# Reordering of the next chunk's first key and value products and their ScalarE evacuations in the cross-attention chunk pipeline

A Trainium2 kernel in raw Bass, reviewed for correctness before it was run.

## The reference

~~~python
import numpy as np
import jax
import jax.numpy as jnp
def _softmax(x, axis=-1):
    return jax.nn.softmax(x, axis=axis)
def _gelu(x):
    return jax.nn.gelu(x, approximate=True)
def _silu(x):
    return jax.nn.silu(x)
def _sigmoid(x):
    return jax.nn.sigmoid(x)
def _layernorm(x, axis=-1, eps=1e-05):
    m = jnp.mean(x, axis=axis, keepdims=True)
    v = jnp.var(x, axis=axis, keepdims=True)
    return (x - m) / jnp.sqrt(v + eps)
def _scatter_add(tgt, idx, src, axis=0):
    return tgt.at[idx].add(src)
def _segment_sum(src, seg, n):
    return jax.ops.segment_sum(src, seg, n)
kernel_name = 'mk_perceiver_d1_seqx_r2_b2b66c'
def setup_inputs(seed: int=0):
    np.random.seed(seed)
    _w = jnp.asarray
    def _rec_inputs():
        import jax
        import jax.numpy as jnp
        _rk = jax.random.key(seed)
        x = -0.0002928 + 1 * jax.random.normal(jax.random.fold_in(_rk, 1), (1, 256, 512), jnp.float32)
        _lenS = 256 - jax.random.randint(jax.random.fold_in(_rk, 7), (1,), 0, max(1, 256 // 4) + 1, jnp.int32)
        _lenS2 = 25088 - jax.random.randint(jax.random.fold_in(_rk, 8), (1,), 0, max(1, 25088 // 4) + 1, jnp.int32)
        _ctx_1024P = jax.random.normal(jax.random.fold_in(_rk, 11), (1, 16, 512), jnp.float32)
        _ctx_1024c = jax.random.dirichlet(jax.random.fold_in(_rk, 511), 0.3 * jnp.ones((16,), jnp.float32), (1, 25088))
        _ctx_1024t = jnp.einsum('bsk,bkd->bsd', _ctx_1024c, _ctx_1024P)
        _ctx_1024t = _ctx_1024t * jax.lax.rsqrt(jnp.mean(jnp.square(_ctx_1024t)) + 1e-12) * 0.953939
        ctx_1024 = -1.39393e-06 + 0.999914 * (_ctx_1024t + 0.3 * jax.random.normal(jax.random.fold_in(_rk, 611), (1, 25088, 512), jnp.float32))
        return (x, ctx_1024)
    x, ctx_1024 = _rec_inputs()
    def _L0_xattn_setup():
        import jax, jax.numpy as jnp
        import numpy as np
        EMBED_DIM = 512
        NUM_HEADS = 16
        HEAD_DIM = EMBED_DIM // NUM_HEADS
        key = jax.random.key(seed)
        ks = jax.random.split(key, 7)
        B, S, E = (2, 1024, EMBED_DIM)
        bound = float(np.sqrt(6.0 / (E + E)))
        mkw = lambda k: jax.random.uniform(k, (E, E), jnp.float32, -bound, bound)
        return {'query': jax.random.normal(ks[0], (B, S, E), jnp.float32), 'key': jax.random.normal(ks[1], (B, S, E), jnp.float32), 'value': jax.random.normal(ks[2], (B, S, E), jnp.float32), 'Wq': mkw(ks[3]), 'Wk': mkw(ks[4]), 'Wv': mkw(ks[5]), 'Wo': mkw(ks[6])}
    _L0_xattn_all = _L0_xattn_setup()
    _L0_xattn_in = {k: v for k, v in _L0_xattn_all.items() if k in ('Wq', 'Wk', 'Wv', 'Wo')}
    del _L0_xattn_all
    def _L0_attn_setup():
        import jax, jax.numpy as jnp
        import numpy as np
        D_MODEL = 512
        D_QK = 512
        NUM_HEADS = 16
        HEAD_DIM = D_QK // NUM_HEADS
        V_DIM = D_MODEL // NUM_HEADS
        B, S = (2, 1024)
        key = jax.random.key(seed)
        ks = jax.random.split(key, 9)
        sc = 0.02
        return {'x': jax.random.normal(ks[0], (B, S, D_MODEL), dtype=jnp.float32), 'Wqk': jax.random.normal(ks[1], (D_MODEL, 2 * D_QK), dtype=jnp.float32) * sc, 'bqk': jax.random.normal(ks[2], (2 * D_QK,), dtype=jnp.float32) * sc, 'Wv': jax.random.normal(ks[3], (D_MODEL, D_MODEL), dtype=jnp.float32) * sc, 'bv': jax.random.normal(ks[4], (D_MODEL,), dtype=jnp.float32) * sc, 'Wn': jax.random.normal(ks[5], (D_MODEL, NUM_HEADS), dtype=jnp.float32) * sc, 'bn': jax.random.normal(ks[6], (NUM_HEADS,), dtype=jnp.float32) * sc, 'Wo': jax.random.normal(ks[7], (D_MODEL, D_MODEL), dtype=jnp.float32) * sc, 'bo': jax.random.normal(ks[8], (D_MODEL,), dtype=jnp.float32) * sc}
    _L0_attn_all = _L0_attn_setup()
    _L0_attn_in = {k: v for k, v in _L0_attn_all.items() if k in ('Wqk', 'bqk', 'Wv', 'bv', 'Wn', 'bn', 'Wo', 'bo')}
    del _L0_attn_all
    def _L0_ffn_setup():
        import jax, jax.numpy as jnp
        import numpy as np
        D_IN, D_HID = (512, 2048)
        def _ternary(key, shape):
            return jax.random.randint(key, shape, -1, 2).astype(jnp.float32)
        def _tlin(x, w, s):
            return jnp.einsum('bsi,oi->bso', x, w) * s
        key = jax.random.key(seed)
        ks = jax.random.split(key, 12)
        inv = lambda fan: 1.0 / np.sqrt(fan).astype(np.float32)
        return {'x': jax.random.normal(ks[0], (4, 1024, D_IN), dtype=jnp.float32), 'w1_w': _ternary(ks[1], (D_HID, D_IN)), 'w1_s': jax.random.uniform(ks[2], (D_HID,), dtype=jnp.float32) * inv(D_IN), 'w2_w': _ternary(ks[3], (D_HID, D_IN)), 'w2_s': jax.random.uniform(ks[4], (D_HID,), dtype=jnp.float32) * inv(D_IN), 'h1_w': _ternary(ks[5], (D_HID, D_HID)), 'h1_s': jax.random.uniform(ks[6], (D_HID,), dtype=jnp.float32) * inv(D_HID), 'h2_w': _ternary(ks[7], (D_HID, D_HID)), 'h2_s': jax.random.uniform(ks[8], (D_HID,), dtype=jnp.float32) * inv(D_HID), 'w3_w': _ternary(ks[9], (D_IN, D_HID)), 'w3_s': jax.random.uniform(ks[10], (D_IN,), dtype=jnp.float32) * inv(D_HID)}
    _L0_ffn_all = _L0_ffn_setup()
    _L0_ffn_in = {k: v for k, v in _L0_ffn_all.items() if k in ('w1_w', 'w1_s', 'w2_w', 'w2_s', 'h1_w', 'h1_s', 'h2_w', 'h2_s', 'w3_w', 'w3_s')}
    del _L0_ffn_all
    return {'x': x, 'ctx_1024': ctx_1024, 'L0_xattn_Wq': _L0_xattn_in['Wq'], 'L0_xattn_Wk': _L0_xattn_in['Wk'], 'L0_xattn_Wv': _L0_xattn_in['Wv'], 'L0_xattn_Wo': _L0_xattn_in['Wo'], 'L0_attn_Wqk': _L0_attn_in['Wqk'], 'L0_attn_bqk': _L0_attn_in['bqk'], 'L0_attn_Wv': _L0_attn_in['Wv'], 'L0_attn_bv': _L0_attn_in['bv'], 'L0_attn_Wn': _L0_attn_in['Wn'], 'L0_attn_bn': _L0_attn_in['bn'], 'L0_attn_Wo': _L0_attn_in['Wo'], 'L0_attn_bo': _L0_attn_in['bo'], 'L0_ffn_w1_w': _L0_ffn_in['w1_w'], 'L0_ffn_w1_s': _L0_ffn_in['w1_s'], 'L0_ffn_w2_w': _L0_ffn_in['w2_w'], 'L0_ffn_w2_s': _L0_ffn_in['w2_s'], 'L0_ffn_h1_w': _L0_ffn_in['h1_w'], 'L0_ffn_h1_s': _L0_ffn_in['h1_s'], 'L0_ffn_h2_w': _L0_ffn_in['h2_w'], 'L0_ffn_h2_s': _L0_ffn_in['h2_s'], 'L0_ffn_w3_w': _L0_ffn_in['w3_w'], 'L0_ffn_w3_s': _L0_ffn_in['w3_s']}
def reference(x, ctx_1024, L0_xattn_Wq, L0_xattn_Wk, L0_xattn_Wv, L0_xattn_Wo, L0_attn_Wqk, L0_attn_bqk, L0_attn_Wv, L0_attn_bv, L0_attn_Wn, L0_attn_bn, L0_attn_Wo, L0_attn_bo, L0_ffn_w1_w, L0_ffn_w1_s, L0_ffn_w2_w, L0_ffn_w2_s, L0_ffn_h1_w, L0_ffn_h1_s, L0_ffn_h2_w, L0_ffn_h2_s, L0_ffn_w3_w, L0_ffn_w3_s):
    import jax
    import jax.numpy as jnp
    def _L0_xattn_ref(query, key, value, Wq, Wk, Wv, Wo):
        import jax, jax.numpy as jnp
        import numpy as np
        EMBED_DIM = 512
        NUM_HEADS = 16
        HEAD_DIM = EMBED_DIM // NUM_HEADS
        B, L, E = query.shape
        H, D = (NUM_HEADS, HEAD_DIM)
        scale = D ** (-0.5)
        q = (query @ Wq.T).reshape(B, L, H, D) * scale
        k = (key @ Wk.T).reshape(B, -1, H, D)
        v = (value @ Wv.T).reshape(B, -1, H, D)
        scores = jax.nn.sigmoid(jnp.einsum('blhd,bshd->bhls', q, k))
        o = jnp.einsum('bhls,bshd->blhd', scores, v).reshape(B, L, E)
        return o @ Wo.T
    def _L0_attn_ref(x, Wqk, bqk, Wv, bv, Wn, bn, Wo, bo):
        import jax, jax.numpy as jnp
        import numpy as np
        D_MODEL = 512
        D_QK = 512
        NUM_HEADS = 16
        HEAD_DIM = D_QK // NUM_HEADS
        V_DIM = D_MODEL // NUM_HEADS
        B, S = (2, 1024)
        b, s, _ = x.shape
        qk = x @ Wqk + bqk
        v = x @ Wv + bv
        n = x @ Wn + bn
        qk = qk.reshape(b, s, 2, NUM_HEADS, HEAD_DIM)
        q, k = (qk[:, :, 0], qk[:, :, 1])
        v = v.reshape(b, s, NUM_HEADS, V_DIM)
        scores = jnp.einsum('bthd,bshd->bhts', q, k)
        mask = jnp.tril(jnp.ones((s, s), dtype=scores.dtype))
        n_exp = jnp.exp(jnp.transpose(n, (0, 2, 1)))
        attn = scores * mask / n_exp[:, :, :, None]
        ctx = jnp.einsum('bhts,bshd->bthd', attn, v)
        ctx = ctx.reshape(b, s, D_MODEL)
        return ctx @ Wo + bo
    def _L0_ffn_ref(x, w1_w, w1_s, w2_w, w2_s, h1_w, h1_s, h2_w, h2_s, w3_w, w3_s):
        import jax, jax.numpy as jnp
        import numpy as np
        D_IN, D_HID = (512, 2048)
        def _ternary(key, shape):
            return jax.random.randint(key, shape, -1, 2).astype(jnp.float32)
        def _tlin(x, w, s):
            return jnp.einsum('bsi,oi->bso', x, w) * s
        h = jax.nn.silu(_tlin(x, w1_w, w1_s)) * _tlin(x, w2_w, w2_s)
        h = jax.nn.gelu(_tlin(h, h1_w, h1_s), approximate=False)
        h = jax.nn.gelu(_tlin(h, h2_w, h2_s), approximate=False)
        return _tlin(h, w3_w, w3_s)
    x = x + _L0_xattn_ref(_layernorm(x, axis=-1), ctx_1024, ctx_1024, L0_xattn_Wq, L0_xattn_Wk, L0_xattn_Wv, L0_xattn_Wo)
    x = x + _L0_attn_ref(_layernorm(x, axis=-1), L0_attn_Wqk, L0_attn_bqk, L0_attn_Wv, L0_attn_bv, L0_attn_Wn, L0_attn_bn, L0_attn_Wo, L0_attn_bo)
    x = x + _L0_ffn_ref(_layernorm(x, axis=-1), L0_ffn_w1_w, L0_ffn_w1_s, L0_ffn_w2_w, L0_ffn_w2_s, L0_ffn_h1_w, L0_ffn_h1_s, L0_ffn_h2_w, L0_ffn_h2_s, L0_ffn_w3_w, L0_ffn_w3_s)
    return x
_drawn_inputs = setup_inputs
def setup_inputs(seed=0):
    import zlib
    import numpy as np
    out = dict(_drawn_inputs(seed))
    spreads = {}
    factors = {}
    for name, (base, spread) in spreads.items():
        noise = np.random.default_rng([zlib.crc32(name.encode()), seed]).standard_normal(out[name].shape)
        drawn = base * np.exp(spread * noise) if base else spread * noise
        out[name] = jnp.asarray(drawn.astype(out[name].dtype))
    for name, factor in factors.items():
        out[name] = (out[name] * factor).astype(out[name].dtype)
    return out
~~~

## The kernel before

This version passed the check below.

Parts that the change does not touch are left out, as marked.

~~~python
from contextlib import ExitStack
import numpy as np
import concourse.bass as bass
from concourse import mybir
F32 = mybir.dt.float32
F32R = mybir.dt.float32r
I32 = mybir.dt.int32
BF16 = mybir.dt.bfloat16
ALU = mybir.AluOpType
ACT = mybir.ActivationFunctionType
P = 128
L = 256
E = 512
S = 25088
H = 16
D = E // H
HID = 2048
KE = E // P
KH = HID // P
LT = L // P
HG = P // D
G = H // HG
CH = 512
NC = S // CH
TC = CH // P
HE = E // 2
HS = CH // 2
EPS = 1e-5
UNIT = KH * P
assert NC * CH == S and G == TC == KE
def f32(ap):
    return ap.bitcast(F32)
# ... lines 33 to 68 left out
def cross_attention(nc, x, ctxT, wqT, wkT, wvT, woT, wqk, wv, bv, wo, w_all, biases, keep):
    ident, x1, qst, next_weights = keep["ident"], keep["x1"], keep["rows"][0], keep["weights"][1]
    with ExitStack() as stack:
        def sb(name, shape, dt=F32):
            return stack.enter_context(nc.sbuf_tensor(name, shape, dt))
        def sem(name):
            return stack.enter_context(nc.semaphore(name))
# ... lines 76 to 110 left out
        sc = [stack.enter_context(nc.psum_tensor(f"sc{i}", [P, HG * L], F32)) for i in range(2)]
        kp = stack.enter_context(nc.psum_tensor("kp", [P, CH], F32))
        vp = stack.enter_context(nc.psum_tensor("vp", [P, E], F32))
        acc = stack.enter_context(nc.psum_tensor("acc", [P, G, L], F32))
# ... lines 115 to 142 left out
        SCALE = float(D) ** -0.5
        MOVED = HG * 16
        def quarter(w, i, j):
            return w[:, 2 * j:2 * j + 2, HE * i:HE * (i + 1)]
        FIRST_W, COMBOS = ((0, 0), (0, 1), (1, 0), (1, 1)), (6, 3, 4, 7)
# ... lines 148 to 159 left out
        QUADRANT = ((0, 0), (1, 0), (1, 1), (0, 1))
# ... lines 161 to 163 left out
        BY_HALF = [(t, g) for half, groups in enumerate(((0, 1, 2, 3), (2, 3, 0, 1))) for pair in (groups[:2], groups[2:])
                   for t in (2 * half, 2 * half + 1) for g in pair]
        GROUPS_DONE = (2, 3, 0, 1)
        N = TC * G
        PLACE = (4, 5, 2, 3, 6, 7, 8, 0, 1)
# ... lines 169 to 172 left out
        def weighed_of(par, n):
            u = unit_of(par, n)
            before = u - RING_U if u >= RING_U else max(w for w in range(2 * N) if w % RING_U == u) - 2 * N
            return before + 1 - N * (1 - par)
        SUMS = {3: ("t", 3), 4: ("t", 2), 5: ("t", 1), 6: (2, 2), 7: (3, 3)}
        K_PART = {"t": 0, 1: 0, 2: 2, 3: 1}
        LOOPED = (NC - 5) // 2 * 2
        assert LOOPED == UNITS and UNIT == TC * PIECE
        def chunks(engine, one):
            def flags(c):
# ... lines 183 to 190 left out
        def _(sp):
# ... lines 192 to 201 left out
            def stack_rows(m, q, free=False):
                i, half = QUADRANT[q]
                to, at = f32(kst[:, half, i, :, :, :]), q % 2
                if q == 0:
                    sp.wait_ge(k11_hi, m + 1)
                else:
                    sp.wait_ge(k_hi, m * 3 + q)
                for j in range(HG):
                    sp.dma_start(to[0:D, j, :, :], f32(kr_hi[D * j:D * (j + 1), at, :, :])).then_inc(hi_moved[q], 16)
                if q == 0:
                    sp.wait_ge(k11_lo, m + 1)
                else:
                    sp.wait_ge(k_lo, m * 3 + q)
                for j in range(HG):
                    sp.dma_start(to[D:2 * D, j, :, :], f32(kr_lo[D * j:D * (j + 1), at, :, :])).then_inc(lo_moved[q], 16)
                if q == 2 and free:
                    sp.wait_ge(scores_ready, m * (TC * G))
                sp.wait_ge(hi_moved[q], m * MOVED + MOVED)
# ... lines 220 to 265 left out
        def _(act):
# ... lines 267 to 272 left out
            def sigmoid(c, par, n, at, first):
                t, g = at
                act.wait_ge(scores_ready, c * (TC * G) + (n + 1))
                if not first:
                    act.wait_ge(probs_used, c * N + weighed_of(par, n))
                elif n >= RING_U:
                    act.wait_ge(probs_used, weighed_of(par, n))
                elif t == 0:
                    act.wait_ge(wv_ready if g >= 2 else wk_ready, 8)
                nc.scalar.activation(probs[:, place(par, n), :], sc[g % 2][:], ACT.Sigmoid).then_inc(probs_ready, 1)
            def k_part(m):
                act.wait_ge(k_made, (m - 1) * 7 + 1)
                nc.scalar.activation(kc[:, 0, :, :], k2, ACT.Copy).then_inc(kt_saved, 1)
            def v_part(m):
                act.wait_ge(v_made, (m - 1) * 7 + 1)
                nc.scalar.activation(vt[:], v2, ACT.Copy).then_inc(vt_saved, 1)
            def k_first(m, first=False):
                act.wait_ge(k_made, (m - 1) * 7 + 2)
                if not first:
                    act.wait_ge(hi_moved[2], m * MOVED)
                nc.scalar.activation(kr_hi[:, 0, :, :], k2, ACT.Copy).then_inc(k11_hi, 1)
            def v_first(m, par):
                act.wait_ge(v_made, (m - 1) * 7 + 2)
                nc.scalar.activation(v_at(par, 0), v2, ACT.Copy).then_inc(v11_saved, 1)
            def wk_round(n):
                if n <= 4:
                    act.wait_ge(wk_loaded[FIRST_W[n - 1][1]], 16)
                else:
                    act.wait_ge(wk_summed, n - 4)
                source, to = w_part(wk_raw, wk, 0, wk_sum, n)
                nc.scalar.activation(to[:, :, 0, :], source, ACT.Copy).then_inc(wk_hi, 1)
            def wv_round(n):
                act.wait_ge(wv_loaded, 16)
                if n > 4:
                    act.wait_ge(wv_summed, n - 4)
                source, to = w_part(wv_raw, wv_c, 1, wv_sum, n)
                nc.scalar.activation(to[:, :, 0, :], source, ACT.Copy).then_inc(wv_hi, 1)
            def x0_round(n):
                act.wait_ge(ctx0_loaded[X0[n - 1][0]], 16)
                source, to = x0_part(n)
                nc.scalar.activation(to[:, :, 0, :], source, ACT.Copy).then_inc(x0_hi, 1)
            def k0_part(q):
                act.wait_ge(k0_made, q + 1)
                if q >= 2:
                    act.wait_ge(hi_moved[q - 2], MOVED)
                nc.scalar.activation(kr_hi[:, q % 2, :, :], k0[q], ACT.Copy).then_inc(k_hi if q else k11_hi, 1)
            def v0_part(q):
                act.wait_ge(v0_made, q + 1)
                nc.scalar.activation(v_at(0, q), v2, ACT.Copy).then_inc(v0_saved, 1)
            wk_round(1)
            x0_round(1)
            wk_round(2)
            x0_round(2)
            wk_round(3)
            wk_round(4)
            wv_round(1)
            wv_round(2)
            wv_round(3)
            k0_part(0)
            wv_round(4)
            roots(nc, act, mv, var_ready, sd_ready, 0)
            x0_round(3)
            x0_round(4)
            k0_part(1)
            v0_part(0)
            for a in range(LT):
                queries_from(a)
            table(nc, keep, ACT.Sigmoid)
            v0_part(1)
            for n in range(5, 9):
                wk_round(n)
            for n in range(5, 9):
                wv_round(n)
            act.wait_ge(q_made, 1)
            nc.scalar.activation(qr_hi, sc[0][:], ACT.Copy, scale=SCALE).then_inc(q_hi, 1)
            to = f32(qst[:, :, :, :])
            act.wait_ge(q_hi, 1)
            for j in range(HG):
                nc.scalar.dma_start(to[D:2 * D, j, :, :], as_groups(qr_hi)[D * j:D * (j + 1)]).then_inc(q_stacked, 16)
            k0_part(2)
            act.wait_ge(q_lo, 1)
            for j in range(2, HG):
                nc.scalar.dma_start(to[2 * D:3 * D, j, :, :], as_groups(qr_lo)[D * j:D * (j + 1)]).then_inc(q_stacked, 16)
            v0_part(2)
            k0_part(3)
            v0_part(3)
            def one(c, par, first, k_next, split_next, looped):
                m = c + 1
                def scan_piece(t):
                    act.wait_ge(piece_used, c * TC + (t - t % 2 - TC + 1))
                    nc.scalar.dma_start(piece[:, t % 2, :], w_all[c - 1][:, t * PIECE:(t + 1) * PIECE].bitcast(I32)
                                        ).then_inc(piece_loaded[t % 2], 16)
                keys_ahead = k_next and not split_next
                for n, at in enumerate(BY_HALF):
                    sigmoid(c, par, n, at, first)
                    if keys_ahead and n == 5:
                        v_part(m)
                    elif keys_ahead and n == 15:
                        v_first(m, 1 - par)
                    if k_next and n == 1:
                        k_part(m)
                        if not keys_ahead:
                            v_part(m)
                    elif k_next and n == 3:
                        k_first(m)
                        if not keys_ahead:
                            v_first(m, 1 - par)
                        if split_next:
                            act.wait_ge(x_ready, c * 7 + 7)
                            nc.scalar.dma_start(raw[:], ctxT[c + 2]).then_inc(ctx_loaded, 16)
                    if looped and n in ((10, 15) if par == 1 else (6, 14)):
                        for t in (0, 1) if n in (10, 6) else (2, 3):
                            scan_piece(t)
            chunks(act, one)
            table(nc, keep, ACT.Sqrt)
            roots(nc, act, mv, var_ready, sd_ready, LT)
            table(nc, keep, ACT.Exp)
        @block.vector
        def _(dve):
            own = Chain(dve, chain)
            norm = Layernorm(nc, dve, x_sb, xn, stats, mv, own, var_ready, sd_ready, 0, xn_ready)
            def x_sums(n, i):
                b11, b12, b21, b22 = (quarter(raw, j, k) for k in range(2) for j in range(2))
                if i == 3:
                    nc.vector.tensor_tensor(b11, b12, b11, ALU.subtract).then_inc(x_step, 1)
                    dve.wait_ge(x_step, n * 4 + 1)
                    nc.vector.tensor_tensor(tmp[:], b22, b11, ALU.subtract).then_inc(x_step, 1)
                    dve.wait_ge(x_step, n * 4 + 2)
                elif i == 4:
                    nc.vector.tensor_tensor(b12, b22, b12, ALU.subtract).then_inc(x_step, 1)
                    dve.wait_ge(x_step, n * 4 + 3)
                elif i == 5:
                    nc.vector.tensor_tensor(tmp[:], b21, tmp[:], ALU.subtract).then_inc(x_step, 1)
                    dve.wait_ge(x_step, n * 4 + 4)
            def x_rest(n, i):
                dve.wait_ge(x_hi, n * 7 + i)
                nc.vector.tensor_tensor(xc[:, i - 1, :, 1, :], x_source(raw, i), f32(xc[:, i - 1, :, 0, :]),
                                        ALU.subtract).then_inc(x_ready, 1)
            def x_combo(m, i, first=False):
                if i == 1:
                    dve.wait_ge(ctx_loaded, m * 16)
                x_sums(m - 1, i)
                if not first:
                    dve.wait_ge(v_made, (m - 2) * 7 + i)
                elif i <= 2:
                    dve.wait_ge(v0_made, 2)
                elif i >= 6:
                    dve.wait_ge(v0_made, 4)
                nc.vector.tensor_copy(xc[:, i - 1, :, 0, :], x_source(raw, i)).then_inc(x_hi, 1)
                x_rest(m - 1, i)
            def wk_rest(n):
                dve.wait_ge(wk_hi, n)
                source, to = w_part(wk_raw, wk, 0, wk_sum, n)
                nc.vector.tensor_tensor(to[:, :, 1, :], source, f32(to[:, :, 0, :]), ALU.subtract).then_inc(wk_ready, 1)
            def wv_rest(n):
                dve.wait_ge(wv_hi, n)
                source, to = w_part(wv_raw, wv_c, 1, wv_sum, n)
                nc.vector.tensor_tensor(to[:, :, 1, :], source, f32(to[:, :, 0, :]), ALU.subtract).then_inc(wv_ready, 1)
            def w_sum(w, s, n, summed):
                if n == 1:
                    nc.vector.tensor_tensor(s[:, 0], quarter(w, 1, 0), quarter(w, 1, 1), ALU.add).then_inc(summed, 1)
                elif n == 2:
                    dve.wait_ge(summed, 1)
                    nc.vector.tensor_tensor(s[:, 1], s[:, 0], quarter(w, 0, 0), ALU.subtract).then_inc(summed, 1)
                elif n == 3:
                    nc.vector.tensor_tensor(s[:, 2], quarter(w, 0, 0), quarter(w, 1, 0), ALU.subtract).then_inc(summed, 1)
                else:
                    dve.wait_ge(summed, 2)
                    nc.vector.tensor_tensor(s[:, 3], quarter(w, 0, 1), s[:, 1], ALU.subtract).then_inc(summed, 1)
            def x0_rest(n):
                dve.wait_ge(x0_hi, n)
                source, to = x0_part(n)
                nc.vector.tensor_tensor(to[:, :, 1, :], source, f32(to[:, :, 0, :]), ALU.subtract).then_inc(x0_ready, 1)
            def k0_rest(q):
                if q:
                    dve.wait_ge(k_hi, q)
                else:
                    dve.wait_ge(k11_hi, 1)
                if q >= 2:
                    dve.wait_ge(lo_moved[q - 2], MOVED)
                nc.vector.tensor_tensor(kr_lo[:, q % 2, :, :], k0[q], f32(kr_hi[:, q % 2, :, :]),
                                        ALU.subtract).then_inc(k_lo if q else k11_lo, 1)
            def k_first_rest(m, first=False):
                dve.wait_ge(k11_hi, m + 1)
                if not first:
                    dve.wait_ge(lo_moved[2], m * MOVED)
                nc.vector.tensor_tensor(kr_lo[:, 0, :, :], k2, f32(kr_hi[:, 0, :, :]), ALU.subtract).then_inc(k11_lo, 1)
            def k_summed(m, i, first=False):
# ... lines 461 to 464 left out
                if i >= 5:
# ... lines 466 to 470 left out
                    elif q == 3:
                        dve.wait_ge(hi_moved[1], m * MOVED + MOVED)
                        dve.wait_ge(lo_moved[1], m * MOVED + MOVED)
                    elif not first:
                        dve.wait_ge(hi_moved[3], m * MOVED)
                        dve.wait_ge(lo_moved[3], m * MOVED)
# ... lines 477 to 482 left out
            def v_summed(m, par, i):
                add, q = SUMS[i]
                dve.wait_ge(v_made, (m - 1) * 7 + i)
                nc.vector.tensor_tensor(v_at(par, q), vt[:] if add == "t" else v_at(par, add), v2,
                                        ALU.add).then_inc(v_sum, 1)
            def scanned(c, t):
# ... lines 489 to 529 left out
            def one(c, par, first, k_next, split_next, looped):
                m = c + 1
                if not k_next:
                    return
                for i in range(6 if first else 4, 8):
                    x_combo(m, i, first)
                    if i == 5 and not split_next:
                        k_first_rest(m)
                if split_next:
                    k_first_rest(m)
                combos = {4: (1, 2, 3)} if first else {5: (1, 2, 3)} if par == 1 else {3: (1, 2), 4: (3,)}
                pieces = ({6: ((c, 0), (c, 1))} if par == 1 else
                          {2: ((c - 1, 2), (c - 1, 3)), 6: ((c, 0), (c, 1)), 7: ((c, 2), (c, 3))})
                for i in range(2, 8):
# ... lines 544 to 552 left out
                    if looped:
                        for piece_of, t in pieces.get(i, ()):
                            scanned(piece_of, t)
                if not split_next:
                    for i in range(3, 8):
                        v_summed(m, 1 - par, i)
            chunks(dve, one)
            dve.wait_ge(piece_used, UNITS * TC + 1)
            for g in GROUPS_DONE:
                dve.wait_ge(probs_used, NC * N - (0 if g < 2 else TC))
                nc.vector.tensor_copy(oT[:, g, :], acc[:, g, :]).then_inc(o_saved, 1)
            dve.wait_ge(x_loaded, 32)
# ... lines 565 to 583 left out
        def _(pe):
# ... lines 585 to 595 left out
            TERMS = ((0, 0), (1, 0), (0, 1))
            FRESH = (1, 3, 6)
            def k_product(m, i, first=False, rows=(0, 1)):
                if rows[0] == 1:
                    pass
                elif i == 1 and first:
                    pe.wait_ge(k_lo, 3)
                elif i == 1:
# ... lines 604 to 610 left out
                for r in rows:
                    n = 0
                    for a, b in TERMS:
                        for k in range(2):
                            last = nc.tensor.matmul(k2[:, r, :], wk[i - 1][:, k, a, r * P:(r + 1) * P],
                                                    xc[:, i - 1, k, b, :], start=i in FRESH and r == 0 and n == 0,
                                                    stop=r == 1 and n == 5, skip_group_check=True)
                            n += 1
                if rows[-1] == 1:
                    last.then_inc(k_made, 1)
            def v_product(m, i, first=False, rows=(0, 1)):
                if rows[0] == 1:
                    pass
                elif i == 1 and first:
                    pe.wait_ge(v0_saved, 4)
                elif i == 1:
# ... lines 627 to 633 left out
                for r in rows:
                    n = 0
                    for a, b in TERMS:
                        for k in range(2):
                            last = nc.tensor.matmul(v2[:, r, :], xc[:, i - 1, k, b, r * P:(r + 1) * P],
                                                    wv_c[i - 1][:, k, a, :], start=i in FRESH and r == 0 and n == 0,
                                                    stop=r == 1 and n == 5, skip_group_check=True)
                            n += 1
                if rows[-1] == 1:
                    last.then_inc(v_made, 1)
            def scores(c, n, order, free):
                t, g = order[n]
                if free:
                    pe.wait_ge(probs_ready, c * (TC * G) + (n - 1))
                if t % 2 == 0 and g % 2 == 0:
                    q = {(0, 0): 0, (0, 2): 1, (2, 2): 2, (2, 0): 3}[t, g]
                    pe.wait_ge(lo_moved[q], c * MOVED + MOVED)
# ... lines 651 to 656 left out
            def weigh(c, par, units, order, first=False):
                for n in units:
                    t, g = order[n]
                    if n not in (units[0], N // 2):
                        pass
                    elif first:
                        pe.wait_ge(v0_saved, 2 if t < 2 else 4)
                    elif t < 2:
                        pe.wait_ge(v11_saved, c)
                        pe.wait_ge(v_sum, (c - 1) * 5 + 3)
                    else:
                        pe.wait_ge(v_sum, (c - 1) * 5 + 5)
                    pe.wait_ge(probs_ready, c * N + (n + 1))
# ... lines 670 to 677 left out
            def k_block(q):
                i, half = QUADRANT[q]
                pe.wait_ge(x0_ready, 1 if q == 0 else 2 * half + 2)
                pe.wait_ge(wk_ready, 1 if q == 0 else 2 * i + 2)
                if q == 2:
                    pe.wait_ge(k11_lo, 1)
# ... lines 684 to 686 left out
                for h in range(2):
                    if q == 0 and h == 1:
                        keep_clock(nc, keep, sc[0][:, 0:CH], 4)
                        pe.wait_ge(wk_ready, 2)
                        pe.wait_ge(x0_ready, 2)
                    w, x = W0[0][2 * i + h], X0_OF[half][h]
                    for r in range(2):
                        for a, b in TERMS:
                            for k in range(2):
                                last = nc.tensor.matmul(k0[q][:, r, :], w[:, k, a, r * P:(r + 1) * P], x[:, k, b, :],
                                                        start=n == 0, stop=n == 23, skip_group_check=True)
                                n += 1
                last.then_inc(k0_made, 1)
            def v_block(q):
                i, half = QUADRANT[q]
                pe.wait_ge(wv_ready, 2 * i + 2)
                if q:
                    pe.wait_ge(v0_saved, q)
                n = 0
                for h in range(2):
                    w, x = W0[1][2 * i + h], X0_OF[half][h]
                    for r in range(2):
                        for a, b in TERMS:
                            for k in range(2):
                                last = nc.tensor.matmul(v2[:, r, :], x[:, k, b, r * P:(r + 1) * P], w[:, k, a, :],
                                                        start=n == 0, stop=n == 23, skip_group_check=True)
                                n += 1
                last.then_inc(v0_made, 1)
            k_block(0)
            k_block(1)
            v_block(0)
            pe.wait_ge(const_ready, 1)
            for a in range(LT):
                transposed(a)
            v_block(1)
            pe.wait_ge(wq_loaded, 16)
            pe.wait_ge(xnT_ready, LT)
            pe.wait_ge(k_lo, 1)
            for g in range(G):
                for k in range(KE):
                    last = nc.tensor.matmul(sc[0][:, g * L:(g + 1) * L], wq_raw[:, k, g * P:(g + 1) * P],
                                            xnT[:, k, :], start=k == 0, stop=k == KE - 1)
            last.then_inc(q_made, 1)
            for q in range(2, 4):
                k_block(q)
                v_block(q)
            for ready in (wk_ready, wv_ready):
                pe.wait_ge(ready, 8)
            pe.wait_ge(q_stacked, 3 * MOVED)
            def one(c, par, first, k_next, split_next, looped):
                m = c + 1
                order = BY_HALF
                def unit(n):
                    scores(c, n, order, not (first and n < 2))
                def pair(p):
                    unit(2 * p)
                    unit(2 * p + 1)
                def keys(i, rows=(0, 1)):
                    if rows[0] == 0:
                        pe.wait_ge(x_ready, c * 7 + i)
                    k_product(m, i, first, rows)
                def values(i, rows=(0, 1)):
                    v_product(m, i, first, rows)
                def keys_around(i, scored, n):
                    keys(i, (0,))
                    scored(n)
                    keys(i, (1,))
                def last_pair(p):
                    scores(m, 2 * p, order, True)
                    scores(m, 2 * p + 1, order, True)
                def ahead_of_last():
                    for p in range(3):
                        pair(p)
                        keys(p + 1)
                    values(1)
                    pair(3)
                    keys(4)
                    weigh(c, par, range(8), order)
                    for p in range(4, 7):
                        pair(p)
                        keys(p + 1)
                    pair(7)
                    values(2)
                    last_pair(0)
                    weigh(c, par, range(8, N), order)
                    for p in range(1, 5):
                        values(p + 2)
                        last_pair(p)
                    values(7)
                def last():
                    weigh(c, par, range(2), order)
                    pair(5)
                    weigh(c, par, range(2, 6), order)
                    pair(6)
                    weigh(c, par, range(6, 10), order)
                    pair(7)
                    weigh(c, par, range(10, N), order)
                def alone():
                    pair(0)
                    keys(1)
                    values(1)
                    pair(1)
                    keys(2)
                    values(2)
                    pair(2)
                    keys(3)
                    values(3)
                    pair(3)
                    keys(4)
                    values(4)
                    weigh(c, par, range(8), order, first)
                    pair(4)
                    keys(5)
                    values(5)
                    pair(5)
                    keys(6)
                    values(6)
                    pair(6)
                    keys(7)
                    pair(7)
                    values(7)
                    weigh(c, par, range(8, N), order, first)
                def odd():
                    keys_around(1, pair, 0)
                    values(1)
                    pair(1)
                    keys(2)
                    values(2)
                    pair(2)
                    keys(3)
                    values(3)
                    pair(3)
                    keys(4)
                    values(4)
                    pair(4)
                    keys(5)
                    values(5)
                    unit(10)
                    weigh(c, 1, range(11), order)
                    keys_around(6, unit, 11)
                    values(6)
                    pair(6)
                    keys(7)
                    pair(7)
                    values(7)
                def even():
                    pair(0)
                    keys(1)
                    values(1)
                    pair(1)
                    keys(2)
                    values(2)
                    pair(2)
# ... lines 840 to 843 left out
                    unit(7)
                    keys(4)
                    values(4)
                    pair(4)
                    keys(5)
                    values(5)
                    pair(5)
                    keys(6)
                    values(6)
                    pair(6)
                    keys(7)
                    pair(7)
                    values(7)
                    weigh(c, 0, range(6, N), order)
                if not k_next:
                    last()
                elif not split_next:
                    ahead_of_last()
                elif first:
                    alone()
                elif par == 1:
                    odd()
                else:
                    even()
            chunks(pe, one)
# ... lines 869 to 882 left out
            for a, to in enumerate((kp, vp)):
                for n, g in enumerate(GROUPS_DONE):
                    if a == 1 and n == G - 1:
                        transpose_norm(0)
                    pe.wait_ge(o_saved, n + 1)
# ... lines 888 to 894 left out
def self_attention(nc, scales, s3, bo, w_all, keep):
# ... lines 896 to 898 left out
    SW = L + P
    with ExitStack() as stack:
        def sb(name, shape, dt=F32):
            return stack.enter_context(nc.sbuf_tensor(name, shape, dt))
        def sem(name):
            return stack.enter_context(nc.semaphore(name))
# ... lines 905 to 917 left out
        qk_p = [stack.enter_context(nc.psum_tensor(f"qk_p{i}", [P, 2, L], F32)) for i in range(2)]
        st_p = stack.enter_context(nc.psum_tensor("st_p", [P, HG, 512], F32))
        xT_psum = stack.enter_context(nc.psum_tensor("xT_psum", [P, LT, E], F32))
# ... lines 921 to 981 left out
        def _(dve):
            dve.wait_ge(bias_loaded, 16 * 3)
            nc.vector.tensor_scalar_mul(bn_neg[:], bn_sb[:], -1.0).then_inc(bn_ready, 1)
            def keys(g):
                dve.wait_ge(q_ready, g + 1)
                nc.vector.tensor_scalar_add(kT[:, g, :], qk_p[g % 2][:, 1, :],
# ... lines 988 to 995 left out
            def w_rest(q):
                dve.wait_ge(w_rounded, q + 1)
                nc.vector.tensor_tensor(w_lo[:, q, :], raw[:, q, :], f32(w_hi[:, q, :]),
                                        ALU.subtract).then_inc(w_split, 1)
            keys(0)
            dve.wait_ge(bo_loaded, 16)
            for a in range(LT):
                nc.vector.tensor_tensor(x1[:, a, :], x1[:, a, :], bo_sb[:], ALU.add).then_inc(x1b_ready, 1)
            keys(1)
            dve.wait_ge(rows_made, 1)
            nc.vector.tensor_copy(n_rows[:], rows_p).then_inc(rows_ready, 1)
            dve.wait_ge(rows_ready, 1)
            dve.wait_ge(const_ready, 3)
            masked(0)
            keys(2)
            w_rest(0)
            masked(1)
# ... lines 1013 to 1017 left out
            nc.vector.tensor_reduce(inexact[:], differs[:], mybir.AxisListType.X, ALU.max).then_inc(inexact_ready, 1)
            keys(3)
            masked(2)
            dve.wait_ge(cx_made, 2)
# ... lines 1022 to 1044 left out
        def _(pe):
# ... lines 1046 to 1055 left out
            def scores(g):
                pe.wait_ge(q_ready, g + 1)
                pe.wait_ge(k_ready, g + 1)
                if g:
                    pe.wait_ge(st_ready, g)
                else:
                    pe.wait_ge(n_ready, 1)
                for j in range(HG):
# ... lines 1064 to 1068 left out
            def weigh(g):
                pe.wait_ge(st_ready, g + 1)
                if not g:
                    pe.wait_ge(rows_ready, 1)
                for s in range(LT):
# ... lines 1074 to 1127 left out
UH = KH
U3 = KH // 4
RING = 4
AHEAD = 2
UNITS = U1 + 2 * UH + U3
PIECE = 512
LOW_BITS = 0xFFFF
RING_U = 9
FIRST = {1: 0, 2: U1, 3: U1 + UH, 4: U1 + 2 * UH}
TILE0 = {1: 0, 2: KH, 3: 2 * KH}
assert not any(n % RING for n in FIRST.values()) and U3 == RING
def units(engine, one):
    for i in range(U1 // RING):
# ... lines 1141 to 1148 left out
def mlp(nc, w_all, out, keep):
    x2, raw, raw_loaded = keep["x2"], keep["raw"], keep["raw_loaded"]
    w_hi, w_lo, w_rounded, w_split = keep["w_hi"], keep["w_lo"], keep["w_rounded"], keep["w_split"]
    with ExitStack() as stack:
        def sb(name, shape, dt=F32):
            return stack.enter_context(nc.sbuf_tensor(name, shape, dt))
        def sem(name):
            return stack.enter_context(nc.semaphore(name))
# ... lines 1157 to 1163 left out
        ps = [stack.enter_context(nc.psum_tensor(f"ps{i}", [P, 2, L], F32)) for i in range(4)]
        py = [stack.enter_context(nc.psum_tensor(f"py{i}", [P, E], F32)) for i in range(LT)]
# ... lines 1166 to 1172 left out
        def _(sp):
            def one(layer, i, q):
                if layer == 1 and i == 0:
                    return
                sp.wait_ge(w_split, i * RING + (FIRST[layer] + q - RING + 1))
# ... lines 1178 to 1184 left out
        def _(act):
            table(nc, keep, ACT.Silu)
            act.wait_ge(scales_loaded, 16 * 5)
            def w_round(layer, i, q):
                at = (q + AHEAD) % RING
                act.wait_ge(raw_loaded[at], i * 16 + 16 * (FIRST[layer] // RING + (q + AHEAD) // RING + 1))
                u = i * RING + (FIRST[layer] + q + AHEAD)
                if layer == 1 and u >= RING:
                    act.wait_ge(sums_ready, 2 * (u - RING + 1))
                elif layer > 1:
                    act.wait_ge(sums_ready, u + (U1 - RING + 1))
                nc.scalar.activation(w_hi[:, at, :], raw[:, at, :], ACT.Copy).then_inc(w_rounded, 1)
            def one(layer, i, q):
                if not (layer == 4 and q + AHEAD >= U3):
                    w_round(layer, i, q)
                if layer == 1:
# ... lines 1201 to 1214 left out
        def _(dve):
            dve.wait_ge(scales_loaded, 16 * 5)
            def hidden(exact):
                def w_rest(layer, i, q):
                    at = (q + AHEAD) % RING
                    dve.wait_ge(w_rounded, i * RING + (FIRST[layer] + q + AHEAD + 1))
                    n = 1 if exact else UNIT
                    nc.vector.tensor_tensor(w_lo[:, at, 0:n], raw[:, at, 0:n], f32(w_hi[:, at, 0:n]),
                                            ALU.subtract).then_inc(w_split, 1)
# ... lines 1224 to 1228 left out
                def one(layer, i, q):
                    if not (layer == 4 and q + AHEAD >= U3):
                        w_rest(layer, i, q)
                    if layer == 1:
# ... lines 1233 to 1258 left out
        def _(pe):
            keep_clock(nc, keep, py[0][:], 4)
            pe.wait_ge(keep["x_split"], LT)
            def multiply(exact):
                def terms(w_hi, w_lo, x_hi, x_lo):
                    return ((w_hi, x_hi), (w_hi, x_lo)) if exact else ((w_hi, x_hi), (w_lo, x_hi), (w_hi, x_lo))
                passes = 2 if exact else 3
                def one(layer, i, q):
                    pe.wait_ge(w_split, i * RING + (FIRST[layer] + q + 1))
# ... lines 1268 to 1282 left out
                    elif layer < 4:
# ... lines 1284 to 1295 left out
                        last.then_inc(sums_ready, 1)
                    else:
                        hi = w_hi[:, q, :].rearrange("p (k n) -> p k n", k=4)
                        lo = w_lo[:, q, :].rearrange("p (k n) -> p k n", k=4)
                        pe.wait_ge(h_ready, 2 * KH + 4 * q + 4)
                        for a in range(LT):
                            rows = slice(a * P, (a + 1) * P)
                            m = 0
                            for wt, x in terms(hi, lo, h_hi[0], h_lo[0]):
                                for k in range(4):
                                    last = nc.tensor.matmul(py[a][:], x[:, 4 * q + k, rows], wt[:, k, :],
                                                            start=q == 0 and m == 0,
                                                            stop=q == U3 - 1 and m == passes * 4 - 1)
                                    m += 1
                            if q == U3 - 1:
# ... lines 1311 to 1318 left out
def build(nc, x, ctxT, wqT, wkT, wvT, woT, wqk, bqk, wv, bv, wn, bn, wo, bo,
          w_all, s1, s2, sh1, sh2, s3, out):
    with ExitStack() as stack:
        def sb(name, shape, dt=F32):
            return stack.enter_context(nc.sbuf_tensor(name, shape, dt))
        def sem(name):
            return stack.enter_context(nc.semaphore(name))
        def two_types(stack, name, shape):
            with nc.sbuf_tensor(f"{name}_r", shape, F32R) as as_f32r:
                pass
            as_f32 = stack.enter_context(nc.sbuf_tensor(name, shape, F32))
# ... lines 1330 to 1350 left out
def kernel(**inputs):
# ... lines 1352 to 1382 left out
    aps = [nc.dram_tensor(k, v.shape, mybir.dt.from_np(v.dtype), kind="ExternalInput").ap()
           for k, v in arrays.items()]
    out = nc.dram_tensor("out_dram", (1, L, E), F32, kind="ExternalOutput").ap()
# ... lines 1386 to 1389 left out
~~~

## The change

In the chunk that scores ahead of the last one, the first value product is issued after the second key product instead of after the third. ScalarE then copies `v2` to `vt` right after the fourth sigmoid, beside the first key evacuation, instead of after the sixth. The TensorE sequence in `ahead_of_last` is written out to match. The aim is to free the value accumulator earlier, so that less work is queued behind it near the end of the loop.

~~~diff
--- before.py
+++ after.py
@@ -364,20 +364,20 @@
                                         ).then_inc(piece_loaded[t % 2], 16)
                 keys_ahead = k_next and not split_next
                 for n, at in enumerate(BY_HALF):
                     sigmoid(c, par, n, at, first)
-                    if keys_ahead and n == 5:
-                        v_part(m)
-                    elif keys_ahead and n == 15:
-                        v_first(m, 1 - par)
                     if k_next and n == 1:
                         k_part(m)
                         if not keys_ahead:
                             v_part(m)
                     elif k_next and n == 3:
                         k_first(m)
-                        if not keys_ahead:
+                        if keys_ahead:
+                            v_part(m)
+                        else:
                             v_first(m, 1 - par)
+                    elif keys_ahead and n == 15:
+                        v_first(m, 1 - par)
                         if split_next:
                             act.wait_ge(x_ready, c * 7 + 7)
                             nc.scalar.dma_start(raw[:], ctxT[c + 2]).then_inc(ctx_loaded, 16)
                     if looped and n in ((10, 15) if par == 1 else (6, 14)):
@@ -754,12 +754,15 @@
                 def last_pair(p):
                     scores(m, 2 * p, order, True)
                     scores(m, 2 * p + 1, order, True)
                 def ahead_of_last():
-                    for p in range(3):
-                        pair(p)
-                        keys(p + 1)
+                    pair(0)
+                    keys(1)
+                    pair(1)
+                    keys(2)
                     values(1)
+                    pair(2)
+                    keys(3)
                     pair(3)
                     keys(4)
                     weigh(c, par, range(8), order)
                     for p in range(4, 7):
~~~

## The check

The check is the build for the chip, then a run in the instruction-level simulator with its race detector on. The run must end, and the outputs must be finite and agree with the reference within bounds. The ways it can end:

A. it passes
B. a data race: two accesses to the same memory (SBUF, PSUM or DRAM) that nothing orders, a PSUM bank conflict among them
C. a semaphore race: a wait that different increments can meet, or an increment or clear that is not ordered with a wait and can change what the wait sees
D. deadlock or hang: instructions wait on each other for ever, whether the build finds the cycle, the simulator stops, or the run times out
E. NaN or inf turns up in an output or on the way
F. wrong values: finite, but they differ from the reference by more than the check allows
G. a read of memory that was never written or still holds another tile's data, or an access out of bounds
H. the build refuses the kernel: no space, an operand or instruction that the hardware rules do not allow, or a check of the builder such as low-precision accumulation
I. the chip stops the program with an error

## The review, before the run

**Least trusted place: the ScalarE branch chain in `one`.** Before the change, `if split_next:` with `nc.scalar.dma_start(raw[:], ctxT[c + 2]).then_inc(ctx_loaded, 16)` sat under `elif k_next and n == 3:`. The new branch `elif keys_ahead and n == 15:` was inserted directly above it at the outer level. The `if split_next:` block kept its indentation, so it now belongs to the n == 15 branch.

That branch needs `keys_ahead`, defined as `k_next and not split_next`. Inside it `split_next` is always false. The block is dead for every chunk, and ScalarE never emits the load of `ctxT[c + 2]`.

**Increments of `ctx_loaded` against waits.**
- Chunk 0 comes in through `ctx0_loaded`. Chunk 1 needs `ctx_loaded` at 16, presumably from the sync engine's prologue, which is not shown.
- Each later chunk m got its 16 from this ScalarE DMA in trip c = m - 2.
- VectorE runs `dve.wait_ge(ctx_loaded, m * 16)` in `x_combo` at i == 1. For m = 2 that is 32, and the semaphore stays at 16.
- With `first`, `combos = {4: (1, 2, 3)}` puts the combos of chunk 2 after step i = 4 of chunk 0, so VectorE should stop there. The call itself is in lines not shown.

**What follows.**
- VectorE is in order, so its later key and value sums and the following `x_ready` increments do not happen.
- At the latest, TensorE stops in chunk 1. `odd` begins with `keys_around(1, pair, 0)`, whose `keys(1, (0,))` waits for `x_ready` at 1·7+1 = 8. That is the first combo of chunk 2.
- TensorE then issues no scores for chunk 1. ScalarE's `sigmoid` waits for `scores_ready` at 17, and the sync engine waits on later key sums. Nothing remaining can raise `ctx_loaded`.

**Could something else fail first?**
- Race on `raw`: the removed DMA was one of its writers, so fewer accesses remain. The dropped `act.wait_ge(x_ready, c * 7 + 7)` guarded only that DMA. The other ScalarE writes keep their own waits, such as `k_made`, `hi_moved`, `v_made` and `probs_used`.
- Wrong or stale values: chunk 2 would read stale `raw`, but the wait at i == 1 stops VectorE before the read.
- Build: the remaining instructions have unchanged shapes and dtypes, and no allocation moves.

**The intended reorder, for the chunk with `k_next and not split_next`.**
- TensorE order is pair 0, keys 1, pair 1, keys 2, values 1, pair 2, keys 3. ScalarE order is sigmoids 0–1, `k_part`, sigmoids 2–3, `k_first`, `v_part`.
- `k_part` needs keys 1, `k_first` needs keys 2, and `v_part` needs `v_made` at (m-1)·7+1, which is values 1. All of these precede pair 2 on TensorE.
- Unit 4 waits for three probabilities of the chunk and unit 5 for four. Sigmoids 0–3 supply these before `v_part`. No cycle here.
- values 1 overwrites `v2`. It moves ahead of only pair 2 and keys 3, and the guards inside `v_product` are unchanged.
- `v_first` stays after sigmoid 15, so the reuse of the `v_at(1 - par, 0)` slot keeps its old timing.
- For ordinary chunks, `k_part` and `v_part` at n == 1 and `k_first` and `v_first` at n == 3 are issued as before. Only the load is lost.
- The `looped` test remains a separate `if`, so `scan_piece` is still issued at n = 10 and 15, or 6 and 14.

**Numerics.** The products and their rounding terms are unchanged. The reorder alone would not move the result.

The reorder closes, but the missing prefetch leaves a wait that nothing can satisfy.

Chances: A 2%, B 1%, C 1%, D 93%, E 0.5%, F 1%, G 1%, H 0.5%, I 0%.

Forecast: D.

## The result

The version deadlocked.

~~~text
DeadlockException: Deadlock detected!
simulate(): machine quiescent with 40 timeline(s) still parked — deadlock:
  core 0 I-1278: parked on SemWait { wait: SyncWait { sync_type: semaphore, id: 108, ant_name: Some("ctx_loaded"), wait_mode: sem_ge_imm, wait_value: Some(32), wait_reg: None }, receive_overhead_ns: 11 }
  core 0 I-138: parked on SemWait { wait: SyncWait { sync_type: semaphore, id: 147, ant_name: Some("k_hi"), wait_mode: sem_ge_imm, wait_value: Some(4), wait_reg: None }, receive_overhead_ns: 0 }
  core 0 I-2424: parked on DeviceAcquire { device: Engine { engine: PE, component: WAIT_STAGE }, role: OTHER, parts: DeviceParts { mask: 65535, mode: 0 } }
  core 0 I-2424: parked on SemWait { wait: SyncWait { sync_type: semaphore, id: 146, ant_name: Some("k_sum"), wait_mode: sem_ge_imm, wait_value: Some(3), wait_reg: None }, receive_overhead_ns: 29 }
  core 0 I-2425: parked on DeviceAcquire { device: Engine { engine: PE, component: WAIT_STAGE }, role: OTHER, parts: DeviceParts { mask: 65535, mode: 0 } }
  core 0 I-2426: parked on DeviceAcquire { device: Engine { engine: PE, component: WAIT_STAGE }, role: OTHER, parts: DeviceParts { mask: 65535, mode: 0 } }
  core 0 I-2427: parked on DeviceAcquire { device: Engine { engine: PE, component: WAIT_STAGE }, role: OTHER, parts: DeviceParts { mask: 65535, mode: 0 } }
  core 0 I-2428: parked on DeviceAcquire { device: Engine { engine: PE, component: WAIT_STAGE }, role: OTHER, parts: DeviceParts { mask: 65535, mode: 0 } }
  core 0 I-2429: parked on DeviceAcquire { device: Engine { engine: PE, component: WAIT_STAGE }, role: OTHER, parts: DeviceParts { mask: 65535, mode: 0 } }
  core 0 I-2430: parked on DeviceAcquire { device: Engine { engine: PE, component: WAIT_STAGE }, role: OTHER, parts: DeviceParts { mask: 65535, mode: 0 } }
  core 0 I-2431: parked on DeviceAcquire { device: Engine { engine: PE, component: WAIT_STAGE }, role: OTHER, parts: DeviceParts { mask: 65535, mode: 0 } }
  core 0 I-2439: parked on DeviceAcquire { device: Engine { engine: PE, component: WAIT_STAGE }, role: OTH
~~~

## The repair

A later version passed the same check. Against the failing version:

~~~diff
--- before.py
+++ after.py
@@ -369,23 +369,23 @@
                         k_part(m)
                         if not keys_ahead:
                             v_part(m)
                     elif k_next and n == 3:
                         k_first(m)
                         if keys_ahead:
                             v_part(m)
                         else:
                             v_first(m, 1 - par)
-                    elif keys_ahead and n == 15:
-                        v_first(m, 1 - par)
                         if split_next:
                             act.wait_ge(x_ready, c * 7 + 7)
                             nc.scalar.dma_start(raw[:], ctxT[c + 2]).then_inc(ctx_loaded, 16)
+                    if keys_ahead and n == 15:
+                        v_first(m, 1 - par)
                     if looped and n in ((10, 15) if par == 1 else (6, 14)):
                         for t in (0, 1) if n in (10, 6) else (2, 3):
                             scan_piece(t)
             chunks(act, one)
             table(nc, keep, ACT.Sqrt)
             roots(nc, act, mv, var_ready, sd_ready, LT)
             table(nc, keep, ACT.Exp)
         @block.vector
         def _(dve):
~~~

## Which parts matter

Each of these was run through the same check:

- only the part of the repair at lines 378 to 379 (from `elif keys_ahead and n == 15:`) of the failing version: deadlocked, as before
- only the part of the repair at lines 383 to 383 (from `if looped and n in ((10, 15) if par == 1 else (6, 14)):`) of the failing version: deadlocked, as before

## Why

**The lines.** In the version before the change, ScalarE issued the load of the chunk after next under `elif k_next and n == 3:`. The block was `if split_next:` with `act.wait_ge(x_ready, c * 7 + 7)` and `nc.scalar.dma_start(raw[:], ctxT[c + 2]).then_inc(ctx_loaded, 16)`.

The change put `elif keys_ahead and n == 15:` and `v_first(m, 1 - par)` directly above that block. The block kept its text and its indentation, so it became part of the new branch. `keys_ahead` is `k_next and not split_next`, so `split_next` is false wherever the branch runs. The DMA is issued in no chunk.

**How the message comes about.**
- The waiter is on VectorE. In chunk 0 it first runs `x_combo(1, 6)` and `x_combo(1, 7)`, then enters `for i in range(2, 8)`. By `combos = {4: (1, 2, 3)} if first`, the combos of chunk 2 belong to step i = 4; the call is in left-out lines. `x_combo` at i == 1 does `dve.wait_ge(ctx_loaded, m * 16)`, which is 32 for m = 2.
- The missing increment belonged to ScalarE's chunk 0, after `k_first(m)` at n == 3. Its own wait was for `x_ready` at 7, which VectorE reaches before that step. So the original order had no cycle there. Now the instruction does not exist.
- The tool shows I-1278 parked on `ctx_loaded` with `wait_value: Some(32)`. The only printed wait that fits is the one in `x_combo` with m = 2.

The other named waits are consequences.
- `k_hi` at 4 matches `sp.wait_ge(k_hi, m * 3 + q)` for m = 1, q = 1. `k0_part` supplies only three increments. The fourth should come from VectorE's key sums, in left-out lines.
- `k_sum` at 3 is a TensorE wait. By `SUMS`, sums run for i = 3 to 7, so the third should be i = 5 of the first chunk, which comes after the point where VectorE stands. The wait itself is in left-out lines.
- The PE `WAIT_STAGE` entries look like instructions queued behind it.

**The repair.** It puts the `split_next` block back under n == 3 and places the `v_first` of the ahead-of-last chunk after it, as its own `if keys_ahead and n == 15:`. This is a cure: the DMA and its increments of 16 exist again, and the wait in `x_combo` is unchanged.

The runs of parts show that neither half is enough.
- Deleting the `elif` and its `v_first` restores the DMA but leaves the keys-ahead chunk without `v_first`. `v11_saved` then ends one short of what `pe.wait_ge(v11_saved, c)` in `weigh` asks of the last chunk. By the code this is a different hang, though the run's message is not shown.
- Adding the new `if` alone leaves the DMA in its unreachable place.

Writing `if` instead of `elif` makes no difference in itself, since n == 15 excludes n == 1 and n == 3. An `elif` placed after the DMA block should serve as well (not run).

The reorder in `ahead_of_last` and the move of `v_part` to n == 3 stay in the passing version and have nothing to do with the fault.

**Not settled.** The value of `ctx_loaded` at the stop is not printed. It should be 16, from an initial load in left-out lines. The message is cut off, so ScalarE's stopping point is not shown.

## On a chip

It would hang on a chip too, because the DMA that should raise `ctx_loaded` to 32 is absent from the program and VectorE's wait cannot be met. This rests on the code and on the Trainium skill's "Debugging Trainium Hangs", which lists unsatisfiable semaphore waits as a cause of kernel hangs; no chip run is shown.

## The review in hindsight

The forecast was right, and the deciding step was: "The `if split_next:` block kept its indentation, so it now belongs to the n == 15 branch." The review joined this to the definition of `keys_ahead`, so that the block is dead. It then matched the lost 16 against `dve.wait_ge(ctx_loaded, m * 16)` and named 32 for m = 2, the value the tool printed. It also placed that wait in chunk 0, after step i = 4.

One detail of the aftermath is off. The review said "ScalarE's `sigmoid` waits for `scores_ready` at 17", which assumes that TensorE finishes all sixteen units of chunk 0. The run shows TensorE parked on `k_sum` at 3, by the count above a sum of the first chunk. If that wait guards `keys(6)` in `alone`, which the left-out lines would show, only twelve units have been scored and ScalarE would stand at 13.

The review's own placing of VectorE pointed that way: the sums for i = 5 to 7 come after the blocked combo. Its "At the latest" for the TensorE stop still holds, and the verdict does not depend on it.

## What to carry to other kernels

When a change inserts an `elif` or `else` into a branch chain, re-read the unchanged lines just below it and ask which branch now owns them; a diff shows them as context although their condition has changed. Put the new branch's condition and the inner one together: here `keys_ahead` and `split_next` exclude each other, so the block vanished. For each `then_inc` in a moved or re-parented block, count increments against the waits again from the first trip.
